# A change to a kernel

A Trainium2 kernel in raw Bass. Each change is traced through the code before it is run; then its result is given, and at the end why.

## The inputs

From the reference program:

~~~python
kernel_name = 'mk_macaron_d1_jaxref_r4_4f53df'
_drawn_inputs = setup_inputs
def setup_inputs(seed: int=0):
    np.random.seed(seed)
    _w = jnp.asarray
    def _L0_attn_setup():
        import jax, jax.numpy as jnp
        import numpy as np
        B, S, D, H, R = (8, 256, 256, 8, 32)
        DH = D // H
        def _lowrank(xh, U, V, b):
            t = jnp.einsum('bshd,hrd->bshr', xh, V)
            return jnp.einsum('bshr,hdr->bshd', t, U) + b
        key = jax.random.key(seed)
        ks = jax.random.split(key, 10)
        p = lambda k, shape: jax.random.normal(k, shape, dtype=jnp.float32) * 0.02
        return {'x': jax.random.normal(ks[0], (B, S, D), dtype=jnp.float32), 'Uq': p(ks[1], (H, DH, R)), 'Vq': p(ks[2], (H, R, DH)), 'bq': p(ks[3], (H, DH)), 'Uk': p(ks[4], (H, DH, R)), 'Vk': p(ks[5], (H, R, DH)), 'bk': p(ks[6], (H, DH)), 'Uv': p(ks[7], (H, DH, R)), 'Vv': p(ks[8], (H, R, DH)), 'bv': p(ks[9], (H, DH))}
    _L0_attn_in = _L0_attn_setup()
    def _L0_ffn_setup():
        import math
        import jax, jax.numpy as jnp
        import numpy as np
        B, T, D = (4, 1024, 256)
        H = 16
        HD = D // H
        CAP = int(1024 * 0.125)
        DFF = int(D * 4 * 2 / 3)
        EPS = 1e-06
        def rmsnorm(x, g):
            return x * jax.lax.rsqrt(jnp.mean(x * x, axis=-1, keepdims=True) + EPS) * g
        key = jax.random.key(seed)
        ks = jax.random.split(key, 9)
        s = lambda k, shape: jax.random.normal(k, shape, jnp.float32) * 0.02
        return {'x': jax.random.normal(ks[0], (B, T, D), jnp.float32), 'w_router': s(ks[1], (D,)), 'W_qkv': s(ks[2], (3 * D, D)), 'W_out': s(ks[3], (D, D)), 'g1': jnp.ones((D,), jnp.float32), 'g2': jnp.ones((D,), jnp.float32), 'W1': s(ks[4], (DFF, D)), 'W2': s(ks[5], (DFF, D)), 'W3': s(ks[6], (D, DFF))}
    _L0_ffn_in = _L0_ffn_setup()
    _d = {'L0_attn_x': _L0_attn_in['x'], 'L0_attn_Uq': _L0_attn_in['Uq'], 'L0_attn_Vq': _L0_attn_in['Vq'], 'L0_attn_bq': _L0_attn_in['bq'], 'L0_attn_Uk': _L0_attn_in['Uk'], 'L0_attn_Vk': _L0_attn_in['Vk'], 'L0_attn_bk': _L0_attn_in['bk'], 'L0_attn_Uv': _L0_attn_in['Uv'], 'L0_attn_Vv': _L0_attn_in['Vv'], 'L0_attn_bv': _L0_attn_in['bv'], 'L0_ffn_w_router': _L0_ffn_in['w_router'], 'L0_ffn_W_qkv': _L0_ffn_in['W_qkv'], 'L0_ffn_W_out': _L0_ffn_in['W_out'], 'L0_ffn_g1': _L0_ffn_in['g1'], 'L0_ffn_g2': _L0_ffn_in['g2'], 'L0_ffn_W1': _L0_ffn_in['W1'], 'L0_ffn_W2': _L0_ffn_in['W2'], 'L0_ffn_W3': _L0_ffn_in['W3']}
    _x0 = _d['L0_attn_x']
    _d['L0_attn_x'] = jax.random.normal(jax.random.fold_in(jax.random.key(seed), 1), (8, 2048, 256), dtype=_x0.dtype)
    del _x0
    return _d
def setup_inputs(seed=0):
    import zlib
    import numpy as np
    out = dict(_drawn_inputs(seed))
    spreads = {'L0_ffn_g1': (1.0, 0.6), 'L0_ffn_g2': (1.0, 0.6)}
    factors = {'L0_attn_Uq': 8.0,
     'L0_attn_Vq': 8.0,
     'L0_attn_bq': 8.0,
     'L0_attn_Uk': 8.0,
     'L0_attn_Vk': 8.0,
     'L0_attn_Uv': 8.0,
     'L0_attn_Vv': 8.0,
     'L0_attn_bv': 4.111,
     'L0_ffn_w_router': 8.0,
     'L0_ffn_W_qkv': 8.0,
     'L0_ffn_W_out': 8.0,
     'L0_ffn_W1': 8.0,
     'L0_ffn_W2': 8.0,
     'L0_ffn_W3': 8.0}
    for name, (base, spread) in spreads.items():
        noise = np.random.default_rng([zlib.crc32(name.encode()), seed]).standard_normal(out[name].shape)
        drawn = base * np.exp(spread * noise) if base else spread * noise
        out[name] = jnp.asarray(drawn.astype(out[name].dtype))
    for name, factor in factors.items():
        out[name] = (out[name] * factor).astype(out[name].dtype)
    return out
~~~

## The kernel

This version passes the check below. Parts that the changes do not touch are left out, as marked.

~~~python
from contextlib import ExitStack, contextmanager
import concourse.bass as bass
from concourse import mybir
P = 128
F32 = mybir.dt.float32
F32R = mybir.dt.float32r
U32 = mybir.dt.uint32
I32 = mybir.dt.int32
ALU = mybir.AluOpType
ACT = mybir.ActivationFunctionType
AX = mybir.AxisListType
B, S, D = 8, 2048, 256
T = S // P
H, DH = 8, 32
HG = P // DH
NG = H // HG
# ... lines 17 to 25 left out
    def __init__(self, engine, semaphore, base=0):
        self.engine, self.semaphore, self.base, self.n = engine, semaphore, base, 0
# ... lines 28 to 38 left out
def score_pass(nc, tag, x, add, w_router, y, scores):
    adding = add is not None
# ... lines 41 to 45 left out
    with ExitStack() as ctx:
# ... lines 47 to 49 left out
        def sem(name):
            handle = nc.alloc_semaphore(f"{tag}_{name}")
            used.append(handle)
            return handle
# ... lines 54 to 63 left out
        ones = sb("ones", [P, P])
        ident = sb("ident", [P, P])
# ... lines 66 to 104 left out
        def _(pool):
            nc.gpsimd.memset(ones[:], 1.0).then_inc(id_ready, 1)
            pool.wait_ge(id_ready, 1)
            nc.gpsimd.affine_select(out=ident[:], in_=ones[:], compare_op=ALU.is_equal, fill=0.0, base=0,
# ... lines 109 to 119 left out
        def _(dve):
            dve.wait_ge(w_in, 16)
            own = Chain(dve, dve_own)
            own.step(nc.vector.reduce_sum(wsum[:], w[:], AX.X))
            dve.wait_ge(w_copied, 1)
            with dve.Fori(0, GROUPS // NBUF) as i:
                own = Chain(dve, dve_own, i * NBUF * OWN + 1)
                for k in range(NBUF):
# ... lines 128 to 149 left out
                    own.step(nc.vector.reciprocal(v[7], v[6]))
# ... lines 151 to 162 left out
        def _(act):
            act.wait_ge(w_in, 16)
            nc.scalar.copy(pw[:, 0:D], w[:]).then_inc(w_copied, 1)
# ... lines 166 to 179 left out
            nc.scalar.copy(sT[:], pt[:]).then_inc(sT_done, 1)
# ... lines 181 to 186 left out
        def _(pe):
            pe.wait_ge(id_ready, 2)
            pe.wait_ge(scores_done, GROUPS)
            nc.tensor.transpose(pt[:], sall[:].rearrange("p b t -> p (b t)"), ident[:]).then_inc(transposed, 1)
class FfnWeights:
    COUNT = 8 * 16
    def __init__(self, nc, tag, ctx, w_qkvT, w_outT, g1, g2, w1T, w2T, w3T):
        NC = D // P
# ... lines 195 to 215 left out
def pick_tokens(nc, tag, scores, picked, weights):
    QUARTERS = 4
    Q = B * QUARTERS
    L = S // QUARTERS
    with ExitStack() as ctx:
# ... lines 221 to 223 left out
        def sem(name):
            handle = nc.alloc_semaphore(f"{tag}_{name}")
            used.append(handle)
            return handle
# ... lines 228 to 231 left out
        ones = sb("ones", [Q, Q])
        ident = sb("ident", [Q, Q])
# ... lines 234 to 242 left out
        before = sb("before", [P, 2, Q])
# ... lines 244 to 273 left out
        def _(pool):
            nc.gpsimd.memset(ones[:], 1.0).then_inc(consts, 1)
# ... lines 276 to 280 left out
            nc.gpsimd.affine_select(out=ident[:], in_=ones[:], compare_op=ALU.is_equal, fill=0.0, base=0,
# ... lines 282 to 285 left out
        def _(dve):
            nc.vector.memset(before[:], 0.0).then_inc(zeroed, 1)
# ... lines 288 to 305 left out
            for b in range(B):
                first, end = b * QUARTERS, (b + 1) * QUARTERS
                for q in range(first, end):
                    for side, lists, op in ((0, (first, q), ALU.is_ge), (1, (q + 1, end), ALU.is_gt)):
# ... lines 310 to 313 left out
                        nc.vector.tensor_scalar(
                            junk[:, n % 4, 0:(lists[1] - lists[0]) * CAP],
                            all_top[:, lists[0]:lists[1], :].rearrange("p q c -> p (q c)"), topT[:, q:q + 1], None,
                            op, ALU.add, accum_out=before[:, side, q:q + 1]).then_inc(counted, 1)
                        n += 1
                dve.wait_ge(counted, n)
                own.step(nc.vector.tensor_tensor(rank[:, first:end], before[:, 0, first:end],
                                                 before[:, 1, first:end], ALU.add))
# ... lines 322 to 330 left out
        def _(pe):
# ... lines 332 to 334 left out
            nc.tensor.transpose(pt[:, 0, :], top[:], ident[:])
            nc.tensor.transpose(pt[:, 1, :], indexf[:], ident[:]).then_inc(transposed, 1)
# ... lines 337 to 344 left out
def routed_ffn(nc, tag, x, add, picked, weights, y):
    adding = add is not None
    NB = 4
    ROUNDS = B // NB
    NC = D // P
# ... lines 350 to 352 left out
    with ExitStack() as ctx:
# ... lines 354 to 356 left out
        def sem(name):
            handle = nc.alloc_semaphore(f"{tag}_{name}")
            used.append(handle)
            return handle
# ... lines 361 to 363 left out
        ones = sb("ones", [P, P])
        zeros = sb("zeros", [P, P])
        ident = sb("ident", [P, P])
# ... lines 367 to 385 left out
        oT = sb("oT", [P, NC, NB, P])
# ... lines 387 to 422 left out
        pv_done = sem("pv_done")
# ... lines 424 to 454 left out
        def _(pool):
            for i in range(ROUNDS):
                for b in range(i * NB, i * NB + NB):
                    rows = bass.IndirectOffsetOnAxis(ap=picked[:, b:b + 1], axis=0)
                    nc.gpsimd.indirect_dma_start(out=xs[:, b, :], out_offset=None, in_=x, in_offset=rows
                                                 ).then_inc(x_in[b], 16)
                    if adding:
                        nc.gpsimd.indirect_dma_start(out=ads[:, b, :], out_offset=None, in_=add, in_offset=rows
                                                     ).then_inc(x_in[b], 16)
            own = Chain(pool, consts)
            own.step(nc.gpsimd.memset(ones[:], 1.0))
            own.step(nc.gpsimd.memset(zeros[:], 0.0))
            nc.gpsimd.affine_select(out=ident[:], in_=ones[:], compare_op=ALU.is_equal, fill=0.0, base=0,
# ... lines 468 to 470 left out
            nc.gpsimd.affine_select(out=head_half[:], in_=ones[:, 0:GH], compare_op=ALU.is_ge, fill=0.0, base=0,
# ... lines 472 to 497 left out
        def _(dve):
            dve.wait_ge(consts, 6)
            own = Chain(dve, dve_own)
            own.step(nc.vector.tensor_reduce(parity[:], head_of[:].rearrange("p (a two) -> p two a", two=2),
                                             AX.X, ALU.add))
# ... lines 503 to 511 left out
            for i in range(ROUNDS):
# ... lines 513 to 528 left out
                own.step(nc.vector.reciprocal(c(i, 5), c(i, 4)))
# ... lines 530 to 535 left out
                own.step(nc.vector.reciprocal(c(i, 5), c(i, 9)))
                newton(i, 5, 8, 6, 11, scale_ready)
            for i in range(ROUNDS):
# ... lines 539 to 549 left out
                def mask(s):
# ... lines 551 to 555 left out
                    own.step(nc.vector.tensor_reduce(rowmax[:, s], att[:, s], AX.X, ALU.max, negate=True))
                    nc.vector.tensor_scalar(rowmax[:, s], rowmax[:, s], ATT_SCALE, None, ALU.mult).then_inc(max_done, 1)
                def normalize(s):
                    dve.wait_ge(exp_done, at(s))
                    nc.vector.reciprocal(rowsum[:, s], rowsum[:, s]).then_inc(recip_done, 1)
                    dve.wait_ge(recip_done, at(s))
                    nc.vector.tensor_tensor(
                        att[:, s, 0:DVE_HEADS], att[:, s, 0:DVE_HEADS],
                        rowsum[:, s, 0:DVE_HEADS].unsqueeze(2).to_broadcast([P, DVE_HEADS, P]),
                        ALU.mult).then_inc(dve_probs_done, 1)
                mask(0)
                mask(1)
                for s in range(NB):
                    normalize(s)
                    if s + 2 < NB:
                        mask(s + 2)
                for s in range(NB):
                    o = ps[:, BANK_O + s % 2, :].rearrange("p (g two t) -> p two g t", g=NC, two=2)
                    dve.wait_ge(pv_done, at(s))
                    own.step(nc.vector.tensor_scalar(odd[:, s % 2], o[:, 1], parity[:, 1:2], None, ALU.mult))
                    nc.vector.scalar_tensor_tensor(oT[:, :, s, :], o[:, 0], parity[:, 0:1], odd[:, s % 2],
# ... lines 577 to 587 left out
                own.step(nc.vector.reciprocal(c(i, 5), c(i, 14)))
# ... lines 589 to 610 left out
        def _(act):
# ... lines 612 to 626 left out
            for i in range(ROUNDS):
# ... lines 628 to 636 left out
                for g in range(NC):
                    nc.scalar.copy(qT[:, g].rearrange("p s t -> p (s t)"), ps[:, BANK_Q + g, :]).then_inc(qT_copied, 1)
                act.wait_ge(v_done, i + 1)
                nc.scalar.copy(v[:].rearrange("p (b s) d -> p b (s d)", b=2),
# ... lines 641 to 647 left out
                for s in range(NB):
                    for half in range(2):
                        act.wait_ge(probs_turned, (i * NB + s) * 2 + half + 1)
                        if s >= 2 and half == 0:
                            act.wait_ge(pv_done, at(s - 2))
                        nc.scalar.copy(attT[:, s % 2, half * GH:(half + 1) * GH].rearrange("p (b h) t -> p b (h t)", b=2),
# ... lines 654 to 672 left out
        def _(pe):
            pe.wait_ge(weights_in, WEIGHTS)
            pe.wait_ge(consts, 6)
            for i in range(ROUNDS):
                def at(s):
                    return i * NB + s + 1
                for s in range(NB):
                    pe.wait_ge(hn_done, at(s))
                    for g in range(NC):
                        last = nc.tensor.transpose(ps[:, BANK_H + g, s * P:(s + 1) * P],
                                                   hn[:, at(s) - 1, g * P:(g + 1) * P], ident[:])
# ... lines 684 to 711 left out
                for s in range(NB):
                    pe.wait_ge(dve_probs_done, at(s))
                    pe.wait_ge(pool_probs_done, at(s))
                    for half in range(2):
                        if s > 0 or half > 0:
                            pe.wait_ge(probsT_copied, (i * NB + s) * 2 + half)
                        for j in range(GH):
                            last = nc.tensor.transpose(ps[:, BANK_PT + j // 4, (j % 4) * P:(j % 4 + 1) * P],
                                                       att[:, s, half * GH + j, :], ident[:])
# ... lines 721 to 732 left out
                    last.then_inc(pv_done, 1)
                for s in range(NB):
                    pe.wait_ge(oT_done, at(s))
                    for c in range(NC):
                        last = nc.tensor.matmul(ps[:, BANK_W + s, 0:D], oT[:, c, s, :],
                                                wout[:, c, :], start=(c == 0), stop=(c == NC - 1))
                    last.then_inc(proj_done, 1)
                for s in range(NB):
                    pe.wait_ge(h2_done, at(s))
                    for g in range(NC):
                        last = nc.tensor.transpose(ps[:, BANK_H2 + g, s * P:(s + 1) * P],
                                                   hn[:, at(s) - 1, g * P:(g + 1) * P], ident[:])
# ... lines 745 to 770 left out
def project(nc, tag, x, lowrank, biases, v_bias, qk, v_dram):
    with ExitStack() as ctx:
# ... lines 773 to 775 left out
        def sem(name):
            handle = nc.alloc_semaphore(f"{tag}_{name}")
            used.append(handle)
            return handle
# ... lines 780 to 786 left out
        ones = sb("ones", [P, P])
        ident = sb("ident", [P, P])
# ... lines 789 to 824 left out
        def _(pool):
            nc.gpsimd.memset(ones[:], 1.0).then_inc(consts, 1)
            pool.wait_ge(consts, 1)
            nc.gpsimd.affine_select(out=ident[:], in_=ones[:], compare_op=ALU.is_equal, fill=0.0, base=0,
                                    pattern=[[-1, P]], channel_multiplier=1).then_inc(consts, 1)
        @block.sync
        def _(sp):
            sp.wait_ge(zeroed, 2)
            for n, (u, vt) in enumerate(lowrank):
                for h in range(H):
                    r = (h % HG) * DH
                    sp.dma_start(facV[r:r + DH, n, h // HG, r:r + DH], vt[h]).then_inc(factors_in, 16)
                    sp.dma_start(facU[r:r + DH, n, h // HG, r:r + DH], u[h]).then_inc(factors_in, 16)
# ... lines 838 to 867 left out
        def _(dve):
# ... lines 869 to 890 left out
            def scales(b, k):
# ... lines 892 to 894 left out
                own.step(nc.vector.reciprocal(c[5], c[4]))
# ... lines 896 to 938 left out
        def _(act):
# ... lines 940 to 951 left out
            def pair(i, last_pair=False):
                for k in range(2):
                    b = i * 2 + k
                    for n in range(NQ):
                        at = b * NQ + n
                        act.wait_ge(turned, at + 1)
                        for g in range(NG):
                            nc.scalar.copy(xT[:, n % 2, g, :], pT[:, g, :]).then_inc(xT_copied, 1)
                        if n + 1 < NQ:
                            normal(b, k, n + 1)
                        elif k == 0 or not last_pair:
                            normal(b + 1, 1 - k, 0)
                        act.wait_ge(hi_out[n % 2], b * 32 + (n // 2) * 16)
                        for m in range(2 * NG):
                            act.wait_ge(qk_done, at * 4 + m + 1)
                            nc.scalar.activation(hi[:, n % 2, m], pqk[:, m, :], ACT.Identity,
                                                 bias=bias[:, m // NG, m % NG:m % NG + 1]).then_inc(hi_done, 1)
                        if n == 2 and (k == 0 or not last_pair):
                            roots(b + 1, 1 - k)
            with act.Fori(0, B // 2 - 1) as i:
                pair(i)
            pair(B // 2 - 1, last_pair=True)
        @block.tensor
        def _(pe):
            pe.wait_ge(consts, 2)
            pe.wait_ge(factors_in, FACTORS)
            for n in range(3):
                for g in range(NG):
                    at = (n * NG + g) * P
                    last = nc.tensor.matmul(pT[:, at // 512, at % 512:at % 512 + P], facV[:, n, g, :],
                                            facU[:, n, g, :], start=True, stop=True)
            last.then_inc(w_done, 1)
            pe.wait_ge(w_copied, 2)
            def turn(b, k, n):
                for t in range(TQ):
                    if t == 0 or n == 0:
                        pe.wait_ge(xh_done, b * T + n * TQ + TQ)
                    for g in range(NG):
                        last = nc.tensor.transpose(pT[:, g, t * P:(t + 1) * P],
                                                   xb[:, k, n * TQ + t, g * P:(g + 1) * P], ident[:])
                last.then_inc(turned, 1)
            turn(0, 0, 0)
            def pair(i, last_pair=False):
                for k in range(2):
                    b = i * 2 + k
                    for n in range(NQ):
                        at = b * NQ + n
                        pe.wait_ge(xT_copied, at * NG + NG)
                        for m in range(2 * NG):
                            pe.wait_ge(lo_done, (at - 1) * 4 + m + 1) if n > 0 else pe.wait_ge(lo_done, at * 4)
                            nc.tensor.matmul(pqk[:, m, :], w[:, m // NG, m % NG, :], xT[:, n % 2, m % NG, :],
                                             start=True, stop=True).then_inc(qk_done, 1)
                        if n + 1 < NQ:
                            turn(b, k, n + 1)
                        elif k == 0 or not last_pair:
                            turn(b + 1, 1 - k, 0)
                        pe.wait_ge(v_copied, at * 2)
                        for t in range(TQ):
                            for g in range(NG):
                                last = nc.tensor.matmul(pv[:, t // 2, (t % 2) * D + g * P:(t % 2) * D + (g + 1) * P],
                                                        xT[:, n % 2, g, t * P:(t + 1) * P], w[:, 2, g, :],
                                                        start=True, stop=True)
                        last.then_inc(v_done, 1)
            with pe.Fori(0, B // 2 - 1) as i:
                pair(i)
            pair(B // 2 - 1, last_pair=True)
NCYC = 16
MAX_LEAD = 4
# ... lines 1020 to 1028 stand in the diff
    NU = S // UQ
    NC = S // P
    QT = UQ // P
    TILES = NC * HG
    FOURS = TILES // HG
    BU = NG * NU
    HI_AT = (0, DH, 2 * DH, 3 * DH)
    SHIFT_AT = (3 * DH, 3 * DH, 3 * DH, 2 * DH)
    LAST_ROW = (3 * DH + 1, 3 * DH + 1, 3 * DH + 1, 4 * DH)
    HI_ROWS = ((0, 0, 1), (DH, 1, 2), (2 * DH, 2, 3), (3 * DH, 3, 4))
    Q_LO_ROWS = ((DH, 0, 1), (0, 1, 4))
    K_LO_ROWS = ((2 * DH, 0, 2), (DH, 2, 4))
    LOADS = 8 * 16
    RING = 8
    NQB = 4
    PER_CYC = TILES // NCYC
    SCALE = float(DH) ** -0.5
    dma_sources = [a for a, _ in DMA_PAIRS]
# ... lines 1047 to 1052 stand in the diff
        used = ctx.enter_context(cleared_semaphores(nc))
        def sb(name, shape, dt=F32):
            return ctx.enter_context(nc.sbuf_tensor(f"{tag}_{name}", shape, dt))
        def psum(name, shape):
            return ctx.enter_context(nc.psum_tensor(f"{tag}_{name}", shape, F32))
        def sem(name):
            handle = nc.alloc_semaphore(f"{tag}_{name}")
            used.append(handle)
            return handle
        qs = sb("qs", [P, NQB, HG, UQ], F32R)
        ks = sb("ks", [P, NG, HG, S], F32R)
        v = sb("v", [P, NG, NC, P])
        probs = sb("probs", [P, RING, HG, UQ])
        pool_sum = sb("pool_sum", [P, 2, HG, UQ])
        part_max = sb("part_max", [P, HG, QT, QT])
        neg_max = sb("neg_max", [P, HG * QT])
        max_row = sb("max_row", [HG * QT, P], F32R)
        ones = sb("ones", [P, P])
        ident = sb("ident", [P, P])
        oT = sb("oT", [P, UQ])
# ... lines 1073 to 1082 stand in the diff
        q_in = [sem(f"q_in{n}") for n in range(NQB)]
        k_in = [sem(f"k_in{n}") for n in range(NG)]
# ... lines 1085 to 1090 stand in the diff
        max_row_done = sem("max_row_done")
        max_in = sem("max_in")
        scores = sem("scores")
        exp_done = sem("exp_done")
        pv_done = sem("pv_done")
        pool_added = sem("pool_added")
        dma_added = [sem(f"dma_added{n}") for n in range(2)]
        dma_turn = sem("dma_turn")
        z_done = sem("z_done")
        oT_done = sem("oT_done")
        zT_done = sem("zT_done")
        z_turned = sem("z_turned")
        rz_done = sem("rz_done")
        o_turned = sem("o_turned")
        o_done = sem("o_done")
        o_out = [sem(f"o_out{n}") for n in range(2)]
        block = ctx.enter_context(nc.Block())
        @block.sync
        def _(sp):
            def load_q(b, un):
                g, u, k = un // NU, un % NU, un % NQB
                src = qk[bass.ds(b, 1)].rearrange("a part g (h d) s -> part g d (a h) s", h=HG)
                cols = slice(u * UQ, (u + 1) * UQ)
                for to, first, end in HI_ROWS:
                    sp.dma_start(qs[to:to + DH, k, first:end].bitcast(F32), src[0, g, :, first:end, cols]
                                 ).then_inc(q_in[k], 16)
                for to, first, end in Q_LO_ROWS:
                    sp.dma_start(qs[to:to + DH, k, first:end].bitcast(F32), src[1, g, :, first:end, cols]
                                 ).then_inc(q_in[k], 16)
                for to, first, end in K_LO_ROWS:
                    sp.dma_start(qs[to:to + DH, k, first:end].bitcast(F32), src[0, g, :, first:end, cols]
                                 ).then_inc(q_in[k], 16)
            def load_kv(b, g):
                src = qk[bass.ds(b, 1)].rearrange("a part g (h d) s -> part g d (a h) s", h=HG)
                for part, rows in ((0, HI_ROWS), (0, Q_LO_ROWS), (1, K_LO_ROWS)):
                    for to, first, end in rows:
                        sp.dma_start(ks[to:to + DH, g, first:end].bitcast(F32), src[part, NG + g, :, first:end]
                                     ).then_inc(k_in[g], 16)
                sp.dma_start(v[:, g], v_dram[bass.ds(b * S, S), g * P:(g + 1) * P]
                             .rearrange("(c p) d -> p c d", p=P)).then_inc(v_in[g], 16)
            def row_of_max(unit, un):
                sp.wait_ge(max_row_done, unit + 1)
                for first, end in ((0, HG - 1), (HG - 1, HG)):
                    to = SHIFT_AT[first]
                    sp.dma_start(qs[to:to + 1, un % NQB, first:end].bitcast(F32)
                                 .rearrange("a h (t q) -> a (h t) q", q=P),
                                 max_row[first * QT:end * QT].bitcast(F32)).then_inc(max_in, 16)
            def store(unit, b, un):
                g, u = un // NU, un % NU
                sp.wait_ge(o_done, unit + 1)
                sp.sem_inc(load_turn, 1)
                sp.dma_start(out[bass.ds(b * S + u * UQ, UQ), g * P:(g + 1) * P].rearrange("(t p) c -> p t c", p=P),
                             o[:, un % 2].rearrange("p t h d -> p t (h d)")).then_inc(o_out[un % 2], 16)
            load_q(0, 0)
            load_kv(0, 0)
            load_q(0, 1)
            load_kv(0, 1)
            load_q(0, 2)
            row_of_max(0, 0)
            def batch(b, first_batch=False, last=False):
                for un in range(BU):
                    unit = b * BU + un
                    if un + 3 < BU or not last:
                        sp.wait_ge(scores, unit * TILES)
                        sp.sem_inc(load_turn, 1)
                        load_q(b + (un + 3) // BU, (un + 3) % BU)
                    if un == 0 and not first_batch:
                        sp.wait_ge(pv_done, unit * NC)
                        sp.sem_inc(load_turn, 1)
                        load_kv(b, 1)
                    if un == NU and not last:
                        sp.wait_ge(pv_done, unit * NC)
# ... lines 1163 to 1166 left out
                    elif not first_batch:
                        store(unit - 1, b - 1, BU - 1)
                    if un + 1 < BU or not last:
                        row_of_max(unit + 1, un + 1)
                if last:
                    store(b * BU + BU - 1, b, BU - 1)
            batch(0, first_batch=True)
            with sp.Fori(1, B - 1) as b:
                batch(b)
            batch(B - 1, last=True)
            for k in range(2):
                sp.wait_ge(o_out[k], B * BU // 2 * 16)
        @block.gpsimd
        def _(pool):
            nc.gpsimd.memset(ones[:], 1.0).then_inc(consts, 1)
            pool.wait_ge(consts, 1)
            nc.gpsimd.affine_select(out=ident[:], in_=ones[:], compare_op=ALU.is_equal, fill=0.0, base=0,
                                    pattern=[[-1, P]], channel_multiplier=1).then_inc(consts, 1)
            pool.wait_ge(consts, 2)
            pool.wait_ge(zero_rows, 2)
            for first, end in ((0, HG - 1), (HG - 1, HG)):
                to = SHIFT_AT[first]
                nc.gpsimd.memset(ks[to:to + 1, :, first:end].bitcast(F32), 1.0).then_inc(ones_row, 1)
            def batch(b, first_batch=False):
                for un in range(BU):
                    unit = b * BU + un
                    acc = pool_sum[:, un % 2]
                    def start_pair(d):
                        a, c = DMA_PAIRS[d]
                        pool.wait_ge(pv_done, unit * NC + c + 1)
                        pool.sem_inc(dma_turn, 1)
                        nc.gpsimd.dma_start(probs[:, c % RING], probs[:, a % RING], accum_op=ALU.add
                                            ).then_inc(dma_added[(un * ND + d) % 2], 16)
                    for n in range(ADDS):
                        for d in range(ND):
                            if DMA_BEFORE_ADD[d] == n:
                                start_pair(d)
                        c = pool_chunks[n + 1]
                        paired = [d for d in range(ND) if DMA_PAIRS[d][1] == c]
                        if paired:
                            k = un * ND + paired[0]
                            pool.wait_ge(dma_added[k % 2], (b * (BU * ND // 2) + k // 2 + 1) * 16)
                        else:
                            pool.wait_ge(exp_done, unit * TILES + c * HG + HG)
                        if n == 0:
                            if un > 1 or not first_batch:
                                pool.wait_ge(z_done, unit - 1)
                            a = probs[:, pool_chunks[0] % RING]
                        else:
                            pool.wait_ge(pool_added, unit * ADDS + n)
                            a = acc
                        nc.gpsimd.tensor_tensor(acc, a, probs[:, c % RING], ALU.add).then_inc(pool_added, 1)
            batch(0, first_batch=True)
            with pool.Fori(1, B) as b:
                batch(b)
        @block.vector
        def _(dve):
            odd_one = slice(SHIFT_AT[HG - 1], SHIFT_AT[HG - 1] + DH)
            nc.vector.memset(ks[odd_one, :, HG - 1].bitcast(F32), 0.0).then_inc(zero_rows, 1)
            nc.vector.memset(qs[odd_one, :, HG - 1].bitcast(F32), 0.0).then_inc(zero_rows, 1)
            def part_max_of(unit, n, first_unit=False):
                if n == 0 and not first_unit:
# ... lines 1229 to 1236 stand in the diff
                    nc.vector.tensor_reduce(neg_max[:], part_max[:].rearrange("p h t c -> p (h t) c"), AX.X, ALU.max,
# ... lines 1238 to 1244 stand in the diff
            for n in range(MAX_LEAD):
                part_max_of(1, n)
            def batch(b, first_batch=False, last=False):
                def normalize(prev, un_close):
                    k = (un_close - 1) % 2
                    dve.wait_ge(rz_done, prev + 1)
                    dve.wait_ge(o_turned, prev + 1)
# ... lines 1252 to 1270 stand in the diff
            batch(0, first_batch=True)
            with dve.Fori(1, B - 1) as b:
                batch(b)
            batch(B - 1, last=True)
        @block.scalar
        def _(act):
            def row_of_max(unit, bank, first_unit=False):
                act.wait_ge(max_turned, unit + 1)
                if not first_unit:
                    act.wait_ge(max_in, unit * 32)
                nc.scalar.copy(max_row[:], ps_s[0:HG * QT, bank, 0:P]).then_inc(max_row_done, 1)
            row_of_max(0, 1, first_unit=True)
            def batch(b, first_batch=False, last=False):
                for un in range(BU):
                    unit = b * BU + un
                    carry = un > 0 or not first_batch
                    def free(c):
                        act.wait_ge(pv_done, unit * NC + c - RING + 1)
                        before = 1 if c < RING else 0
# ... lines 1290 to 1295 stand in the diff
                    def copy_acc(n):
                        act.wait_ge(pv_done, n * NC)
                        if un > 1 or not first_batch:
                            act.wait_ge(o_turned, n - 1)
                        nc.scalar.copy(oT[:], ps_acc[:]).then_inc(oT_done, 1)
                    def copy_z(n):
# ... lines 1302 to 1308 stand in the diff
                            free(c)
                        act.wait_ge(scores, unit * TILES + j + 1)
                        nc.scalar.activation(probs[:, c % RING, h], ps_s[:, j % 2], ACT.Exp, scale=SCALE
# ... lines 1312 to 1318 stand in the diff
                if last:
                    copy_acc(b * BU + BU)
                    copy_z(b * BU + BU)
            batch(0, first_batch=True)
            with act.Fori(1, B - 1) as b:
                batch(b)
# ... lines 1325 to 1337 stand in the diff
                pe.wait_ge(neg_max_done, unit + 1)
                nc.tensor.transpose(ps_s[0:HG * QT, bank, 0:P], neg_max[:], ident[:]).then_inc(max_turned, 1)
            pe.wait_ge(consts, 2)
            pe.wait_ge(q_in[0], LOADS)
            pe.wait_ge(k_in[0], LOADS)
            for n in range(FOURS):
                scores_for_max(0, 0, n, first_unit=True)
            pe.wait_ge(q_in[1], LOADS)
            turn_max(0, 1)
            for n in range(MAX_LEAD):
                scores_for_max(1, 1, n)
            pe.wait_ge(ones_row, 2)
            def batch(b, first_batch=False, last=False):
                for un in range(BU):
                    unit = b * BU + un
                    carry = un > 0 or not first_batch
                    g, u = un // NU, un % NU
                    def pv(n, k, c):
                        if c == 0 and carry:
                            pe.wait_ge(oT_done, n)
                        for h in range(HG):
# ... lines 1359 to 1387 stand in the diff
                        rows = slice(0, LAST_ROW[h])
                        nc.tensor.matmul(ps_s[:, j % 2], ks[rows, g, h, c * P:(c + 1) * P], qs[rows, un % NQB, h, :],
                                         start=True, stop=True).then_inc(scores, 1)
                    def max_four(n):
                        ahead = un + 1 + (n + MAX_LEAD) // FOURS
                        n = (n + MAX_LEAD) % FOURS
                        if ahead >= BU and last:
                            return
                        if n == 0:
# ... lines 1397 to 1403 stand in the diff
                    for i in range(NCYC):
                        turning = i == TURN_MAX_IN and (un + 1 < BU or not last)
                        j = i * PER_CYC
                        if i > 0 or carry:
                            pe.wait_ge(exp_done, unit * TILES + j - 1)
                        score(j)
                        if i > 0 or carry:
                            pe.wait_ge(exp_done, unit * TILES + j)
                        if turning:
                            turn_max(unit + 1, 1)
                        else:
                            if i == 0 and not carry:
                                pe.wait_ge(max_row_done, 1)
                            score(j + 1)
                        if i > 0:
# ... lines 1419 to 1441 stand in the diff
            with pe.Fori(1, B - 1) as b:
                batch(b)
            batch(B - 1, last=True)
def macaron_block(nc, x, qU, qVt, qb, kU, kVt, kb, vU, vVt, vb, w_router, w_qkvT, w_outT, g1, g2, w1T, w2T, w3T,
                  out):
    after_ffn = nc.dram_tensor("after_ffn", [B * S, D], F32).ap()
    attention = nc.dram_tensor("attention", [B * S, D], F32).ap()
    scores = nc.dram_tensor("router_scores", [P, P], F32).ap()
    qk = nc.dram_tensor("qk_parts", [B, 2, 2 * NG, P, S], F32).ap()
    v_dram = nc.dram_tensor("v_tokens", [B * S, D], F32).ap()
    ffn_weights = (w_qkvT, w_outT, g1, g2, w1T, w2T, w3T)
    with nc.sbuf_tensor("picked", [P, B], U32) as picked:
        with ExitStack() as ctx:
            weights = FfnWeights(nc, "w1", ctx, *ffn_weights)
            score_pass(nc, "s1", x, None, w_router, after_ffn, scores)
            pick_tokens(nc, "t1", scores, picked[:], weights)
            routed_ffn(nc, "f1", x, None, picked[:], weights, after_ffn)
        project(nc, "pr", after_ffn, [(qU, qVt), (kU, kVt), (vU, vVt)], [qb, kb], vb, qk, v_dram)
        attend(nc, "at", qk, v_dram, attention)
        with ExitStack() as ctx:
            weights = FfnWeights(nc, "w2", ctx, *ffn_weights)
            score_pass(nc, "s2", after_ffn, attention, w_router, out, scores)
            pick_tokens(nc, "t2", scores, picked[:], weights)
            routed_ffn(nc, "f2", after_ffn, attention, picked[:], weights, out)
def kernel(L0_attn_x, L0_attn_Uq, L0_attn_Vq, L0_attn_bq, L0_attn_Uk, L0_attn_Vk, L0_attn_bk, L0_attn_Uv, L0_attn_Vv,
           L0_attn_bv, L0_ffn_w_router, L0_ffn_W_qkv, L0_ffn_W_out, L0_ffn_g1, L0_ffn_g2, L0_ffn_W1, L0_ffn_W2,
           L0_ffn_W3):
    import numpy as np
    import concourse.bacc as bacc
    from concourse.bass_utils import run_bass_kernel_spmd
    def columns(a):
        return np.ascontiguousarray(np.asarray(a).reshape(-1, P).T)
    def turned(a):
        return np.ascontiguousarray(np.swapaxes(np.asarray(a), -1, -2))
    arrays = {
        "x": np.ascontiguousarray(np.asarray(L0_attn_x).reshape(B * S, D)),
        "qU": turned(L0_attn_Uq), "qV": np.ascontiguousarray(L0_attn_Vq), "qb": columns(L0_attn_bq),
        "kU": turned(L0_attn_Uk), "kV": np.ascontiguousarray(L0_attn_Vk), "kb": columns(L0_attn_bk),
        "vU": turned(L0_attn_Uv), "vV": np.ascontiguousarray(L0_attn_Vv),
        "vb": np.ascontiguousarray(np.asarray(L0_attn_bv).reshape(D)),
        "w_router": np.ascontiguousarray(L0_ffn_w_router),
        "w_qkvT": turned(L0_ffn_W_qkv), "w_outT": turned(L0_ffn_W_out),
        "g1": columns(L0_ffn_g1), "g2": columns(L0_ffn_g2),
        "w1T": turned(L0_ffn_W1), "w2T": turned(L0_ffn_W2), "w3T": turned(L0_ffn_W3),
    }
    nc = bacc.Bacc("TRN2", target_bir_lowering=False, num_devices=1)
    args = [nc.dram_tensor(f"in_{n}", a.shape, mybir.dt.from_np(a.dtype), kind="ExternalInput").ap()
            for n, a in arrays.items()]
    out = nc.dram_tensor("out", [B * S, D], F32, kind="ExternalOutput").ap()
    macaron_block(nc, *args, out)
    result = run_bass_kernel_spmd(nc, [{f"in_{n}": a for n, a in arrays.items()}], core_ids=[0])
    return result.results[0]["out"].reshape(B, S, D)
~~~

## The check

Each version is built for the chip and then run in the instruction-level simulator with its race detector on. The run must end, and the outputs must be finite and agree with the reference within bounds. A version can fail by a data race, a semaphore race, a deadlock, NaN or inf, wrong values, a read of memory that it has not written, or a refusal by the build. The simulator fills memory that was never written with NaN and refuses most reads of bytes that still belong to an earlier tile. The race detector takes semaphore waits and drains, with what follows from them, as order. Queue order serves between TensorE's matmuls and transposes, except in the row-tile case below; on another engine it does not order a compute instruction's write after an earlier compute instruction's read, whatever the distance. It also counts as data races, when nothing orders them, two engines on one PSUM bank and 32-partition quadrant, reads included; two matmuls from different row tiles of one tiling mode into one bank and quadrant; and two Pool instructions in which different Q7 cores both read or both write the same 16 partitions, the cores being counted from each operand's start partition. A wait on an engine's compute instruction covers its earlier compute instructions. Most reads of SBUF or PSUM bytes last written under another tensor's name are refused, padding included.

## Change 1, to the kernel above

~~~diff
--- before.py
+++ after.py
@@ -1020,9 +1020,8 @@
 RAW_CHUNKS = (13, 15)
 DMA_PAIRS = ((3, 4), (5, 6), (7, 8), (9, 10), (11, 12))
 DMA_BEFORE_ADD = (2, 2, 3, 4, 5)
-CLOSE_Z_IN = 3
-TURN_Z_IN = 4
-TURN_O_IN = 6
+CLOSE_IN = 3
+NORM_IN = 4
 TURN_MAX_IN = 13
 def attend(nc, tag, qk, v_dram, out):
     UQ = 512
@@ -1047,6 +1046,9 @@
     pool_chunks = [c for c in range(NC) if c not in RAW_CHUNKS and c not in dma_sources]
     ADDS = len(pool_chunks) - 1
     ND = len(DMA_PAIRS)
+    CLOSE_N = CLOSE_IN + MAX_LEAD
+    def last_bank(n):
+        return HG if n % 2 and n != CLOSE_N else HG - 1
     def adds_through(c):
         return max(pool_chunks.index(c), 1)
     with ExitStack() as ctx:
@@ -1073,10 +1075,10 @@
         zT = sb("zT", [P, UQ])
         rz = sb("rz", [P, QT, HG])
         o = sb("o", [P, 2, QT, HG, DH])
-        ps_max = psum("ps_max", [P, HG, 512])
+        ps_max = psum("ps_max", [P, HG + 1, 512])
         ps_s = psum("ps_s", [P, 2, UQ])
         ps_acc = psum("ps_acc", [P, UQ])
-        ps_misc = psum("ps_misc", [P, 512])
+        ps_close = ps_max[:, HG]
         consts = sem("consts")
         ones_row = sem("ones_row")
         zero_rows = sem("zero_rows")
@@ -1085,6 +1087,7 @@
         v_in = [sem(f"v_in{n}") for n in range(NG)]
         load_turn = sem("load_turn")
         max_scores = sem("max_scores")
+        three_max_done = sem("three_max_done")
         part_max_done = sem("part_max_done")
         neg_max_done = sem("neg_max_done")
         max_turned = sem("max_turned")
@@ -1229,8 +1232,11 @@
                     dve.wait_ge(neg_max_done, unit)
                 t, c = divmod(n, QT)
                 dve.wait_ge(max_scores, unit * FOURS + n + 1)
-                nc.vector.reduce_max(part_max[:, :, t, c], ps_max[:], AX.X).then_inc(part_max_done, 1)
+                nc.vector.reduce_max(part_max[:, 0:HG - 1, t, c], ps_max[:, 0:HG - 1], AX.X).then_inc(three_max_done, 1)
+                k = last_bank(n)
+                nc.vector.reduce_max(part_max[:, HG - 1:HG, t, c], ps_max[:, k:k + 1], AX.X).then_inc(part_max_done, 1)
                 if n == FOURS - 1:
+                    dve.wait_ge(three_max_done, unit * FOURS + FOURS)
                     dve.wait_ge(part_max_done, unit * FOURS + FOURS)
                     if not first_unit:
                         dve.wait_ge(max_turned, unit)
@@ -1238,7 +1244,7 @@
                                             negate=True).then_inc(neg_max_done, 1)
             def invert(unit):
                 dve.wait_ge(z_turned, unit + 1)
-                nc.vector.reciprocal(rz[:], ps_misc[:].rearrange("p (t h d) -> p t h d", t=QT, h=HG)[:, :, :, 0]
+                nc.vector.reciprocal(rz[:], ps_close.rearrange("p (t h d) -> p t h d", t=QT, h=HG)[:, :, :, 0]
                                      ).then_inc(rz_done, 1)
             for n in range(FOURS):
                 part_max_of(0, n, first_unit=True)
@@ -1252,19 +1258,19 @@
                     if un_close > 2 or not first_batch:
                         dve.wait_ge(o_out[k], (b * (BU // 2) + (un_close - 1) // 2) * 16)
                     nc.vector.tensor_tensor(
-                        o[:, k], ps_misc[:].rearrange("p (t h d) -> p t h d", t=QT, h=HG),
+                        o[:, k], ps_close.rearrange("p (t h d) -> p t h d", t=QT, h=HG),
                         rz[:].unsqueeze(3).to_broadcast([P, QT, HG, DH]), ALU.mult).then_inc(o_done, 1)
                 for un in range(BU):
                     unit = b * BU + un
                     carry = un > 0 or not first_batch
                     for i in range(NCYC):
+                        if carry and i == CLOSE_IN:
+                            invert(unit - 1)
+                        if carry and i == NORM_IN:
+                            normalize(unit - 1, un)
                         ahead = un + 1 + (i + MAX_LEAD) // FOURS
                         if ahead < BU or not last:
                             part_max_of(unit + ahead - un, (i + MAX_LEAD) % FOURS)
-                        if carry and i == TURN_Z_IN:
-                            invert(unit - 1)
-                        if carry and i == TURN_O_IN:
-                            normalize(unit - 1, un)
                 if last:
                     invert(b * BU + BU - 1)
                     normalize(b * BU + BU - 1, BU)
@@ -1290,6 +1296,8 @@
                         k = (c - RING) % NC
                         if k in pool_chunks:
                             act.wait_ge(pool_added, (unit - before) * ADDS + adds_through(k))
+                        if k in RAW_CHUNKS and before:
+                            act.wait_ge(z_done, unit)
                         if k in dma_sources:
                             d = (un - before) * ND + dma_sources.index(k)
                             act.wait_ge(dma_added[d % 2], (b * (BU * ND // 2) + d // 2 + 1) * 16)
@@ -1302,7 +1310,7 @@
                         act.wait_ge(z_done, n)
                         if un > 1 or not first_batch:
                             act.wait_ge(z_turned, n - 1)
-                        nc.scalar.copy(zT[:], ps_misc[:]).then_inc(zT_done, 1)
+                        nc.scalar.copy(zT[:], ps_close).then_inc(zT_done, 1)
                     for j in range(TILES):
                         c, h = divmod(j, HG)
                         if h == 0 and (carry or c >= RING):
@@ -1312,7 +1320,7 @@
                                              ).then_inc(exp_done, 1)
                         if carry and j == 1:
                             copy_acc(unit)
-                        if carry and j == CLOSE_Z_IN * PER_CYC + 3:
+                        if carry and j == CLOSE_IN * PER_CYC + 1:
                             copy_z(unit)
                         if j == TURN_MAX_IN * PER_CYC and (un + 1 < BU or not last):
                             row_of_max(unit + 1, 1)
@@ -1325,13 +1333,19 @@
             batch(B - 1, last=True)
         @block.tensor
         def _(pe):
-            def scores_for_max(unit, un, n, first_unit=False):
+            def scores_for_max(unit, un, n, first_unit=False, closed=None):
                 t, c = divmod(n, QT)
                 if n >= 1 or not first_unit:
+                    pe.wait_ge(three_max_done, unit * FOURS + n)
+                if n in (CLOSE_N, CLOSE_N + 1):
                     pe.wait_ge(part_max_done, unit * FOURS + n)
+                elif n >= 2 or not first_unit:
+                    pe.wait_ge(part_max_done, unit * FOURS + n - 1)
+                if n == CLOSE_N + 2 and closed is not None:
+                    pe.wait_ge(o_done, closed)
                 for h in range(HG):
                     rows = slice(HI_AT[h], HI_AT[h] + DH)
-                    last = nc.tensor.matmul(ps_max[:, h], qs[rows, un % NQB, h, t * P:(t + 1) * P],
+                    last = nc.tensor.matmul(ps_max[:, h if h < HG - 1 else last_bank(n)], qs[rows, un % NQB, h, t * P:(t + 1) * P],
                                             ks[rows, un % BU // NU, h, c * 512:(c + 1) * 512], start=True, stop=True)
                 last.then_inc(max_scores, 1)
             def turn_max(unit, bank):
@@ -1359,29 +1373,28 @@
                             last = nc.tensor.matmul(ps_acc[h * DH:(h + 1) * DH, :],
                                                     v[:, k // NU, c, h * DH:(h + 1) * DH], probs[:, c % RING, h],
                                                     start=(c == 0), stop=(c == NC - 1))
-                        if c in RAW_CHUNKS:
-                            if c == RAW_CHUNKS[0] and carry:
-                                pe.wait_ge(o_done, n)
+                        last.then_inc(pv_done, 1)
+                    def close_z(n, k, maxima):
+                        pe.wait_ge(part_max_done, maxima)
+                        for c in RAW_CHUNKS:
                             for h in range(HG):
-                                last = nc.tensor.matmul(ps_misc[h * DH:(h + 1) * DH, :], ones[:, 0:DH],
-                                                        probs[:, c % RING, h], start=(c == RAW_CHUNKS[0]), stop=False)
-                        last.then_inc(pv_done, 1)
-                    def close_z(n, k):
+                                nc.tensor.matmul(ps_close[h * DH:(h + 1) * DH, :], ones[:, 0:DH], probs[:, c % RING, h],
+                                                 start=(c == RAW_CHUNKS[0]), stop=False)
                         pe.wait_ge(pool_added, n * ADDS + ADDS)
                         for h in range(HG):
-                            last = nc.tensor.matmul(ps_misc[h * DH:(h + 1) * DH, :], ones[:, 0:DH],
+                            last = nc.tensor.matmul(ps_close[h * DH:(h + 1) * DH, :], ones[:, 0:DH],
                                                     pool_sum[:, k % 2, h], start=False, stop=True)
                         last.then_inc(z_done, 1)
                     def turn_z(n):
                         pe.wait_ge(zT_done, n)
                         for t in range(QT):
-                            last = nc.tensor.transpose(ps_misc[:, t * P:(t + 1) * P], zT[:, t * P:(t + 1) * P], ident[:])
+                            last = nc.tensor.transpose(ps_close[:, t * P:(t + 1) * P], zT[:, t * P:(t + 1) * P], ident[:])
                         last.then_inc(z_turned, 1)
                     def turn_o(n):
                         pe.wait_ge(rz_done, n)
                         pe.wait_ge(oT_done, n)
                         for t in range(QT):
-                            last = nc.tensor.transpose(ps_misc[:, t * P:(t + 1) * P], oT[:, t * P:(t + 1) * P], ident[:])
+                            last = nc.tensor.transpose(ps_close[:, t * P:(t + 1) * P], oT[:, t * P:(t + 1) * P], ident[:])
                         last.then_inc(o_turned, 1)
                     def score(j):
                         c, h = divmod(j, HG)
@@ -1397,7 +1410,7 @@
                             pe.wait_ge(q_in[ahead % NQB], (b * (BU // NQB) + ahead // NQB + 1) * LOADS)
                             if ahead % NU == 0:
                                 pe.wait_ge(k_in[ahead // NU % NG], (b + ahead // BU + 1) * LOADS)
-                        scores_for_max(unit + ahead - un, ahead, n)
+                        scores_for_max(unit + ahead - un, ahead, n, closed=unit if carry else None)
                     if u == 0:
                         pe.wait_ge(v_in[g], b * 16 + 16)
                     pe.wait_ge(max_in, unit * 32 + 32)
@@ -1419,23 +1432,24 @@
                             pv(unit, un, i - 1)
                         elif carry:
                             pv(unit - 1, (un - 1) % BU, NC - 1)
-                        if carry and i == CLOSE_Z_IN:
-                            close_z(unit - 1, un - 1)
+                        if carry and i == CLOSE_IN:
+                            close_z(unit - 1, (un - 1) % BU,
+                                    (unit + 1) * FOURS + (CLOSE_N - 1 if un + 1 < BU or not last else 0))
+                        if carry and i == NORM_IN:
+                            turn_o(unit)
                         if turning:
                             pe.wait_ge(max_row_done, unit + 2)
                             score(j + 1)
                         for n in range(2, PER_CYC):
                             pe.wait_ge(exp_done, unit * TILES + j + n - 1)
                             score(j + n)
-                        if carry and i == TURN_Z_IN:
+                        if carry and i == CLOSE_IN:
                             turn_z(unit)
-                        if carry and i == TURN_O_IN:
-                            turn_o(unit)
                         max_four(i)
                 if last:
                     pe.wait_ge(exp_done, (b * BU + BU) * TILES)
                     pv(b * BU + BU - 1, BU - 1, NC - 1)
-                    close_z(b * BU + BU - 1, BU - 1)
+                    close_z(b * BU + BU - 1, BU - 1, (b * BU + BU) * FOURS)
                     turn_z(b * BU + BU)
                     turn_o(b * BU + BU)
             batch(0, first_batch=True)
~~~

### Trace

1. Hunks in order.
- Constants: `CLOSE_IN = 3` and `NORM_IN = 4` replace three constants.
- `CLOSE_N = 7`. `last_bank(n)` gives 4 for odd n except 7, else 3.
- PSUM: `ps_max` grows to 5 banks, `ps_misc` goes, and `ps_close = ps_max[:, 4]`.
- A semaphore `three_max_done` is added.
- DVE: the maximum is split in two reduces. `invert` and `normalize` read `ps_close` and run before the maxima of cycles 3 and 4.
- ACT: `free` waits on `z_done` for slots of chunks 13 and 15. `copy_z` moves to j == 13 and reads `ps_close`.
- PE: `scores_for_max` has new waits and a `closed` argument. The raw-chunk matmuls move from `pv` to `close_z`, and `pv` loses `pe.wait_ge(o_done, n)`. `turn_z` runs in cycle 3 and `turn_o` in cycle 4.
- The final close passes `(b * BU + BU) * FOURS`.

2. Space and sizes. PSUM is 5 + 2 + 1 = 8 banks, the same total as 4 + 2 + 1 + 1. The sizes are FOURS = 16, TILES = 64, PER_CYC = 4, BU = 8. The new reduces each take one PSUM input and write fp32 in SBUF, which is legal. Shapes are [128, 3] from [128, 3, 512] and [128, 1] from [128, 1, 512].

3. Does a head-3 score overwrite a bank before its maximum is read? The banks for n = 0..15 are 3,4,3,4,3,4,3,3,3,4,3,4,3,4,3,4.
- n = 2 follows n = 0 in bank 3 and waits for `part_max_done` at base + 1, so maximum 0 is done.
- n = 7 and n = 8 follow n = 6 and n = 7 in bank 3 and wait for base + 7 and base + 8.
- n = 9 follows n = 5 and waits for base + 8.
- n = 0 of the next unit waits for base − 1, which covers maximum 14. n = 1 waits for base, which covers 15.
- Banks 0 to 2 wait for `three_max_done` at base + n every time, except at n = 0 of unit 0.
In unit 0, n = 1 has no part wait, but bank 4 is fresh there. This rotation holds.

4. Is `part_max` complete before `neg_max` is formed? Both `three_max_done` and `part_max_done` are waited for at unit * 16 + 16 first. The two reduces write disjoint columns, and the existing `neg_max_done` wait guards the rewrite.

5. Does a close in a middle unit meet live maxima in bank 4? At unit 5, cycle 3, PE has issued n = 0..6 of unit 6. `close_z` waits for 6 * 16 + 6, so maximum 5, the last one in bank 4, is read. n = 7 and n = 8 go to bank 3. At i = 5, n = 9 is `CLOSE_N + 2` and waits for `o_done >= 5`, which is `normalize(4)`. Bank 4 is therefore returned safely in this unit.

6. Accumulation and row tiles. `start` is set on chunk 13 only, once per 32-partition output quadrant. Chunk 15 and `pool_sum` follow without it. The Trainium skill's PSUM page says groups in different quadrants are independent, and nothing else writes bank 4 meanwhile. The K = 32 scores and the K = 128 close matmuls are separated by semaphores: the close waits for maxima, and n = 9 waits for `o_done`. No row-tile conflict follows.

7. Are raw probabilities kept until the close? Chunks 13 and 15 sit in slots 5 and 7. The next unit's chunk 5, at j = 20, has k = 13 and before = 1, so ACT waits for `z_done >= unit`. The close comes in cycle 3, with scores through 13 already issued. Chunk 7 is guarded likewise. The accumulating DMA destinations are even slots, so neither raw slot is touched.

8. Can cycle 3 deadlock? PE issues scores 12 and 13, then closes. The close needs the previous unit's pool adds, whose `pv_done` inputs were issued earlier. ACT does exp 13, then `copy_z`. Scores 14 and 15 need only exp counts 13 and 14. `turn_z` then meets `zT_done`. DVE waits in `invert` and then takes maximum 7, which PE issues next. In cycle 4, `turn_o` needs `rz_done` and `oT_done`, both already supplied. Maximum 8 comes after `normalize`, while PE's n = 8 needs only maximum 7. No cycle appears.

9. What replaced the removed `o_done` wait in each unit? In most units n = 9 carries it. Now take the last batch, b = 7, un = 7, unit = 63. `max_four(5)` computes ahead = 8 + 9 // 16 = 8, and `if ahead >= BU and last: return` leaves before `scores_for_max`. No PE wait on `o_done >= 63` is executed.

10. Follow bank 4 there. In cycle 4, PE runs `turn_o(63)` and DVE runs `normalize(62, 7)`, which reads `ps_close` and increments `o_done` to 63. After cycle 15, PE waits for `exp_done >= 64 * 64`, runs the last `pv`, and enters `close_z(63, 7, 1024)`. `part_max_done >= 1024` was met by unit 63's own maxima, produced before unit 63's `invert`. The first raw matmul then writes bank 4.

11. Could another wait order this write after `normalize(62)`?
- ACT's exps in unit 63 wait for `pv_done`, `pool_added`, `z_done`, `dma_added` and `scores`. `copy_acc(63)` waits for `o_turned` 62, and `copy_z(63)` for `z_turned` 62. None follows `o_done` 63.
- Pool waits for `pv_done`, `dma_added`, `exp_done`, `z_done` and its own adds.
- The sync queue stores after `o_done`. With un + 1 = 8 and `last`, it runs no `row_of_max` or load that PE later waits on.
- Before the final `close_z`, PE's last wait on DVE is `rz_done >= 63` in `turn_o`. That covers `invert(62)`, which is before `normalize(62)`.
Lines 1163 to 1166 of the sync block are left out, but no later PE wait takes a sync increment in this unit, so they cannot close the gap.

12. The same loss reaches SBUF. The final `invert(63)` writes `rz` after `z_turned` 64, while `normalize(62)` reads `rz` earlier on DVE. That order also came only through the removed wait. On an engine other than TensorE, queue order does not order a compute instruction's write after an earlier compute instruction's read under this check.

13. Forecast. Middle units look sound. In the last unit the final `close_z` writes PSUM bank 4 with nothing ordering it after the DVE read in `normalize(62)`. The actual distance in time is large, so values would probably be right, but the race detector counts semaphores and not distance. The absence of the wait does not depend on the schedule. A data race on `ps_close` is expected, with the `rz` rewrite behind it.

Verdict before the run: it fails with a data race (chance of passing: 6 in 100).

### Result

The version failed with a data race.

~~~text
PsumBankConflict: PSUM bank conflict (core 0): PE WRITE(at_ps_max) and the earlier DVE READ(at_ps_max) both use PSUM bank 4, partitions 0-31, and nothing orders them: the earlier instruction is DVE instruction #3638 and engine PE is only synchronized with DVE instructions through #3637.
Prior Instruction I-7933 : DVE TensorTensor wait:S[at_o_out0]>=496 out=[dt.float32@at_o_set:[[1024, 128], [1, 512]]] in=[dt.float32@at_ps_max_set+2048:[[2560, 128], [1, 512]], dt.float32@at_rz_set:[[16, 128], [1, 16], [0, 32]]] op=AluOpType.mult  update:S[at_o_done]++1
Current Instruction I-22630 :  PE Matmult wait:S[at_part_max_done]>=1024 out=[dt.float32@at_ps_max_set+2048:[[2560, 32], [1, 512]]] in=[dt.float32@at_probs_set+10240:[[16384, 128], [1, 512]], dt.float32@at_ones_set:[[128, 128], [1, 32]]] start_tensor_calc=True stop_tensor_calc=False tile_size=(128, 32) tile_position=(0, 0) 
~~~

## Trying a fix

Steps 9 to 11 found it: DVE #3638 is `normalize(62, 7)`, #3637 is `invert(62)`, and I-22630 is the final `close_z`'s first matmul on bank 4. PE needs `o_done` at 63 there; `max_four(5)` returned before its wait.

~~~diff
--- before.py
+++ after.py
@@ -1450,4 +1450,5 @@
                     pe.wait_ge(exp_done, (b * BU + BU) * TILES)
                     pv(b * BU + BU - 1, BU - 1, NC - 1)
+                    pe.wait_ge(o_done, b * BU + BU - 1)
                     close_z(b * BU + BU - 1, BU - 1, (b * BU + BU) * FOURS)
                     turn_z(b * BU + BU)
~~~

With b = 7 the wait is for 63, the count that `normalize(62, 7)` leaves, so bank 4 is read before the matmul. The final `invert(63)` follows through `z_turned`, which also orders the `rz` rewrite. No deadlock is expected: that normalization needs `turn_o(63)`, issued in cycle 4. A second fault could still show in the short tail, in the later stages, which the change leaves alone, or in the output values. Chance of passing: 93 in 100.

The patched version passed the check.

The pass confirms that the wait for 63 orders the DVE read before the final close; the patched version was not run on a chip. The patch cures the fault and keeps the change whole. PE executes the added wait only in the tail. The `rz` rewrite needs no further edit, though no message showed that race separately. The pass also gives no sign of a second fault in the tail.

## Why change 1 failed

The check counts two engines on one PSUM bank and quadrant as a race unless waits order them, and the Trainium skill's PSUM page says such accesses at once raise an error on the chip. Before the change, `pe.wait_ge(o_done, n)` in `pv` at chunk 13 gave that order. About eleven of the unit's sixteen cycles lie between, so actual overlap on a chip is unclear (not run).

The trace in hindsight. Steps 9 to 11 decided it: the early return, the maxima count that was met too early, and the search for another path from `o_done` 63. The failing run confirmed the pair and the bank.

The patched version's pass supports steps 3 to 8 under the checker. Step 12's `rz` rewrite is not in the message. Step 11 noted the left-out sync lines and did not rest on them. Step 13's view that values would probably be right was not tested.

To carry over. When a wait that guards a shared buffer, such as a PSUM bank, moves into work issued ahead for the next unit, check the last unit, where that work returns early, and find which wait then orders the closing write after the last read.
